# A change to a kernel

A Trainium2 kernel in raw Bass. Each change is traced through the code before it is run; then its result is given, and at the end why.

## The inputs

From the reference program:

~~~python
kernel_name = 'mk_gnn_preln_d4_gnn_r16_a83d61'
~~~

The reference program's inputs, by name, type and shape:

~~~text
x: float32 [3125, 128]
src: int32 [50000]
dst: int32 [50000]
edge_weight: float32 [50000]
L0_gnn_W0: float32 [128, 64]
L0_gnn_b0: float32 [64]
L0_gnn_W1: float32 [128, 64]
L0_gnn_b1: float32 [64]
L0_gnn_fc0: float32 [64, 1]
L0_gnn_bf0: float32 [1]
L0_gnn_fc1: float32 [64, 1]
L0_gnn_bf1: float32 [1]
L1_gnn_W_lin: float32 [128, 128]
L1_gnn_b_lin: float32 [128]
L1_gnn_W_att: float32 [256, 4]
L1_gnn_b_att: float32 [4]
L2_gnn_Wq1: float32 [128, 512]
L2_gnn_bq1: float32 [512]
L2_gnn_Wk1: float32 [128, 512]
L2_gnn_bk1: float32 [512]
L2_gnn_Wv1: float32 [128, 512]
L2_gnn_bv1: float32 [512]
L2_gnn_Ws1: float32 [128, 512]
L2_gnn_bs1: float32 [512]
L2_gnn_Wq2: float32 [512, 256]
L2_gnn_bq2: float32 [256]
L2_gnn_Wk2: float32 [512, 256]
L2_gnn_bk2: float32 [256]
L2_gnn_Wv2: float32 [512, 256]
L2_gnn_bv2: float32 [256]
L2_gnn_Ws2: float32 [512, 128]
L2_gnn_bs2: float32 [128]
L3_gnn_ln_gamma: float32 [128]
L3_gnn_ln_beta: float32 [128]
L3_gnn_W: float32 [128, 256]
L3_gnn_b: float32 [128]
~~~

## The kernel

This version passes the check below. Parts that the changes do not touch are left out, as marked.

~~~python
import concourse.bass as bass
from concourse import mybir
from contextlib import ExitStack
class Steps:
    def __init__(self, eng, sem, i, per, first=0):
        self.eng, self.sem, self.start, self.per, self.n = eng, sem, i * per + first, per, 0
    def did(self, ins):
        self.n += 1
        ins.then_inc(self.sem, 1)
    def link(self, ins):
        self.did(ins)
        self.eng.wait_ge(self.sem, self.start + self.n)
    def end(self):
        assert self.n == self.per, (self.n, self.per)
def gnn_stack(nc, a, out):
# ... lines 16 to 19 left out
    P, F = 128, 128
    N, E = x_in.shape[0], src_in.shape[0]
    NB = -(-N // P)
# ... lines 23 to 34 left out
    T = G * U
    TQ = T // 4
# ... lines 37 to 41 left out
    NG = J // HU
# ... lines 43 to 47 left out
    XH = -(-NB * (PER - 1) // HU)
    NX = XH * HU
    assert 0 < EP <= P and P * JM + EP * HU == E and CH * CB == NB and NG % NS == 0 and NG % 2 == 0 and G * U >= (E + NB * (P - 1)) // P
    ctx = ExitStack()
    with ctx:
# ... lines 53 to 86 left out
        def view(base, at, shape, dt=f32):
# ... lines 88 to 99 left out
        def carve(at, shape, dt=f32):
            return view(work, at, shape, dt)
        accf = acc[:, :, :].rearrange("p a b -> p (a b)")
# ... lines 103 to 106 left out
        ring512 = [carve(0, [2 * HU, 512]), view(accf, 0, [2 * HU, 512])]
# ... lines 108 to 116 left out
        rel_x = carve(10240, [NX])
        alpha_x = carve(10240 + NX, [NX, 4])
        window_f = carve(10240 + 5 * NX, [NX])
        window_x = carve(10240 + 6 * NX, [NX], i32)
        tile_x = carve(10240 + 7 * NX, [NX], i32)
        rel_half = carve(10240 + 8 * NX, [2, HU])
        strips_of = carve(10240 + 8 * NX + 2 * HU, [T // 2], i32)
        strips_x = carve(10240 + 8 * NX + 2 * HU + T // 2, [NX // 2], i32)
# ... lines 125 to 140 left out
        earlier = carve(7296, [2, HU * P], bf16)
# ... lines 142 to 176 left out
        pre = accf[:, 0:1 + NB * J]
# ... lines 178 to 180 left out
        fill = [accf[:, f0:f0 + TP * RW[0]], accf[:, f0 + TP * RW[0]:f0 + TP * (RW[0] + RW[1])]]
# ... lines 182 to 188 left out
        XR = 4 * P
        MASKS = 3076
        def masks(n):
            base, at = (accf, 0) if n < 2 else (bigf, 3 * NP)
            return (base[0:TQ, at:at + XR + 1], base[0:TQ, at + 514:at + 515 + XR],
                    *(base[0:TQ, at + 1028 + 512 * c:at + 1540 + 512 * c] for c in range(4)))
        tot = view(accf, 3076, [4, XR])
        pw = view(accf, 5124, [4, XR])
        run = view(accf, 7172, [4, XR])
        keyR = accf[:, 9220:9220 + XR]
        keyS = accf[:, 9732:9732 + T]
        rows = accf[:, 10148:10148 + 12 * (TQ + 1)].rearrange("p (n r) -> p n r", n=12)
        padk = accf[:, 11408:11408 + T]
        shown = carve(0, [XR, 8])
# ... lines 203 to 207 left out
        h_all, hn_all, msg_all = (accf[:, n * NP:(n + 1) * NP].rearrange("p (b f) -> p b f", f=F) for n in range(3))
        bst = view(accf, 3 * NP, [NB, 6])
        mean_var = view(accf, 3 * NP + 160, [NB, 2])
        dev, inv, shift = (accf[:, 3 * NP + 224 + 32 * n:3 * NP + 224 + 32 * n + NB] for n in range(3))
        st = sb("st", [P, 64])
        ps = ctx.enter_context(nc.psum_tensor("ps", [P, 8, 512], f32))
# ... lines 214 to 225 left out
        rest = view(accf, 12000, [NB, 4])
# ... lines 227 to 233 left out
        hT_all = accf[:, NP:2 * NP]
# ... lines 235 to 238 left out
        picks = view(bigf, 0, [4, NX])
        extra_no = view(bigf, 4 * NX, [NX])
        passed = view(bigf, 5 * NX, [4, NX])
        window_of = blk[0]
        ohw = [carve(4480, [HU * P]), carve(5504, [HU * P]), view(bigf, 0, [HU * P]), view(bigf, 22 * P * 4, [HU * P])]
        by_window = accf.rearrange("p (c j) -> p c j", j=WN)
        extras_from, extras_to, window_less_extra = (accf[:, 11408 + 416 * n:11408 + 416 * n + T] for n in range(3))
        assert T <= 416 and NX <= 128
# ... lines 247 to 286 left out
        s_gate = sem("gate")
# ... lines 288 to 312 left out
        def ph(name):
            if name not in made:
                made[name] = sem(name)
            return made[name]
# ... lines 317 to 319 left out
        SHARED = {"L0h1": "sum", "L0h2": "sum", "L3": "sum", "L2A": "dot", "L2D": "dot"}
        HALVES = G * S4
        RING = {"L0h2": 0, "L1C": HALVES, "L2A": 2 * HALVES, "L2C": 3 * HALVES, "L2D": 4 * HALVES + XH, "L2F": 5 * HALVES + XH}
        CLOSED = {"L0h1": 1, "L0h2": 2, "L1C": 3, "L2F": 4, "L3": 5}
        KEPT = {"L0h1": 1, "L1C": 2, "L2C": 3}
        SCORED = {"L1": 1, "L2A": 2, "L2D": 3}
        BANKS = [range(b, min(b + 4, NB)) for b in range(0, NB, 4)]
        NBK = len(BANKS)
        TURNED = {"n0": 0, "n1": CH + 1, "n2": CH + NBK + 2, "n3": 2 * CH + NBK + 3, "n4": 3 * CH + NBK + 4}
        ROOTS = {"n0": 0, "statistics": CH}
        NORMED = {"n1": 0, "n2": NB, "n3": 2 * NB, "n3b": 3 * NB}
        VARS = {"n1": 0, "n2": 1, "n3": 2, "n3b": 3}
        HT = {"n0": 0, "n1": CH, "n2": CH + NBK, "n3b": 2 * CH + NBK, "n4": 3 * CH + NBK}
        MM = {"n0": 0, "n1": CH + 1, "n3": CH + NBK + 1, "n4": 2 * CH + NBK + 1}
        STORED = {"n0": 0, "n2": CH + 1, "n2b": 2 * CH + 2}
        FILLED = {"n2": 0, "n2b": CH, "n3": 2 * CH}
        ROWS = {"n0": 0, "n2": 16 * CH, "n2b": 32 * CH, "n3": 48 * CH}
        FREE = {"n2": 1, "n2b": 2, "n3": 3}
        ROOTD = float(F) ** -0.5
        SORTED = {"keys_ready": 1, "degrees": 2, "bases": 3, "ends": 4}
# ... lines 340 to 345 stand in the diff
            return EARLIER.get(name, 0) * G * S4 + half_no(i, h)
        def sig(name, what):
            return ph(SHARED.get(name, name) + what)
        def credit(eng, name, what, n):
            if name not in EARLIER:
                eng.sem_inc(sig(name, what), n)
        def gathered(name, i):
            return (rounds[name] * G + i + 1) * HU * 16
        def copied(i, h):
            return (2 * (NG // 2) if h < 2 else 2 * G) * 16 + (i + 1) * 16
        def reloaded(i, h):
            return copied(G - 1, h) + (i + 1) * 16
        def extras_loaded(e):
            return reloaded(G - 1, e % S4) + (e // S4 + 1) * HU * 16
        def values_copied(i, h):
            return reloaded(G - 1, h) + -(-(XH - h) // S4) * HU * 16 + (i + 1) * 16
        def values_reloaded(i, h):
            return values_copied(G - 1, h) + (i + 1) * 16
        def kv_slots(h):
            return ring512[h // 2][:, (h % 2) * HU:(h % 2 + 1) * HU, :]
# ... lines 366 to 390 left out
        def _(sp):
# ... lines 392 to 449 left out
            def rel_rows_out(o):
                sp.wait_ge(s_rele, 2 if o == 0 else 3)
                sp.dma_start(relT_dram[o].rearrange("(q r) e -> r q e", q=4), relTs[0:TQ, :, :]).then_inc(s_relw, 16)
                if o == 0:
                    sp.dma_start(dloT_dram.rearrange("(q r) e -> r q e", q=4), dloTs[0:TQ, :, :]).then_inc(s_relw, 16)
# ... lines 455 to 475 left out
            sp.dma_start(pos_dram.rearrange("(r x) f -> r (x f)", x=XR), shown[0:TQ, :, :].rearrange("p x f -> p (x f)")).then_inc(ph("pos_written"), 16)
# ... lines 477 to 586 left out
        def _(pool):
# ... lines 588 to 602 left out
            def gate(s, n):
                pool.wait_ge(s, n)
                pool.sem_inc(s_gate, 1)
            def scatter(o):
# ... lines 607 to 621 left out
                def group(i, h, nxt, free):
                    gate(s_cp, (o * (NG - 1) + i * NS + h) * 2 + 2)
# ... lines 624 to 636 left out
                for h in range(NS):
                    gate(s_sc[h], (o + 1) * SENT[h] * HU * 16)
                pool.sem_inc(s_scd, 1)
            def gathers(name, o, table, width, landing):
# ... lines 641 to 655 left out
                def half(i, h, nxt, again):
                    gate(ph("indices"), r * G * S4 + half_no(i, h) + 1)
                    if name in RING:
                        gate(ph("ring_free"), RING[name] + half_no(i, h) + 1)
                        if name == "L2A" and not (isinstance(i, int) and i == 0):
                            gate(s_rows[h], copied(i - 1, h))
                        if name == "L2D" and not (isinstance(i, int) and i == 0):
                            gate(s_rows[h], values_copied(i - 1, h))
                        if name == "L2D" and isinstance(i, int) and i == 0 and h >= 2:
                            gate(ph("n2b_evac"), NB + 2 + (h - 1) * HU)
                    elif not (isinstance(i, int) and i == 0):
                        gate(sig(name, "_product"), nth(name, i, h) - S4 + 3)
# ... lines 668 to 679 left out
            gate(s_filled, 32)
            scatter(0)
            gate(s_rec, 16)
            gate(ph("node_rows"), ROWS["n0"] + 16 * CH)
            gate(ph("rows_ready"), 2 * NG)
            gathers("L0h1", 0, t_v0, 128, ring)
            gate(ph("v1_table"), 16)
            gathers("L0h2", 0, t_v1, 65, ring)
            scatter(1)
            gate(ph("pos_written"), 16)
            for b in range(NB):
                nc.gpsimd.indirect_dma_start(
                    node1[:, b, 4:12], None, pos_dram,
                    bass.IndirectOffsetOnAxis(ap=node_pos[:, b:b + 1], axis=0)).then_inc(s_sc[b // CB], 16)
            gate(ph("xl_table"), 16 + 16 * NS)
            gathers("L1C", 1, t_xl, 140, ring140)
            gate(ph("node_rows"), ROWS["n2"] + 16 * CH)
            gathers("L2A", 1, t_h2, F, ring)
            gate(ph("sm_turned"), 5)
            nc.gpsimd.iota(extra_no, [[1, NX]], base=0, channel_multiplier=0, allow_small_or_imprecise_dtypes=True).then_inc(ph("extra_numbers"), 1)
            gate(ph("extra_numbers"), 1)
            gate(ph("tile_cols_kept"), 1)
            for to, c in ((picks, 0), (passed, 1)):
                for q in range(4):
# ... lines 704 to 718 stand in the diff
                return v.unsqueeze(len(v.shape)).to_broadcast(list(v.shape) + [n])
            def one_hots_l2c(m, h, rel, weights, used):
                s = h % 2
                if used:
                    gate(ph("L2C_product"), (m - 4) * HU + HU)
                gate(ph("L2C_plain"), m + 1)
                nc.gpsimd.tensor_tensor(ohw[h].rearrange("p (k h j) -> p k h j", h=4, j=WN),
                                        in_window[:, s, :].rearrange("p (k j) -> p k j", j=WN).unsqueeze(2).to_broadcast([P, HU, 4, WN]),
                                        spread(weights, WN), ALU.mult).then_inc(ph("L2C_onehot"), 1)
            gate(ph("L2C_onehot"), 2)
            for h in (2, 3):
                one_hots_l2c(h, h, rel_w[:, tiles_of(0, h)], alpha[:, tiles_of(0, h), :], False)
            with pool.Fori(1, G) as i:
                for h in range(S4):
                    one_hots_l2c(half_no(i, h), h, rel_w[:, tiles_of(i, h)], alpha[:, tiles_of(i, h), :], True)
            for e in range(XH):
                at = slice(e * HU, (e + 1) * HU)
# ... lines 736 to 741 stand in the diff
        def _(dve):
            V = nc.vector
            flow = Steps(dve, ph("flow"), 0, 0)
            link = flow.link
            def bc(v, n):
                return v.unsqueeze(len(v.shape)).to_broadcast(list(v.shape) + [n])
            link(V.memset(kI, NP))
            link(V.memset(oI, NP))
            link(V.memset(wF, 0.0))
            link(V.memset(fill[0], 0.0))
            link(V.memset(fill[1], 0.0))
            V.memset(bv4[:, :, :], 0.0)
            V.memset(fill[0].rearrange("p (t w) -> p t w", w=RW[0])[:, :, 1], -1.0)
            V.memset(fill[1].rearrange("p (t w) -> p t w", w=RW[1])[:, :, 1], -1.0).then_inc(s_pad, 1)
            V.memset(x[:, NFULL, :], 0.0).then_inc(s_xz, 1)
            link(V.memset(zero_s[:, :], 0.0))
            dve.wait_ge(s_cst, 10)
            link(V.tensor_scalar(flag0, pidx[:, 0:1], float(EP), None, ALU.is_ge))
            link(V.tensor_scalar(padb[:, JM:JE], padb[:, JM:JE], flag0[:, 0:1], None, ALU.mult))
            link(V.tensor_copy(iota_s, iota_f[:, :]))
# ... lines 762 to 869 left out
            def layer_norm(s, xin, root_ready, to=hs):
# ... lines 871 to 877 left out
                s.link(V.reciprocal(st[:, 40:40 + CB], st[:, 32:32 + CB]))
# ... lines 879 to 909 left out
            with dve.Fori(0, CH) as i:
# ... lines 911 to 914 left out
                s.end()
# ... lines 916 to 933 left out
            def encode(hop, agg, dg):
# ... lines 935 to 940 left out
                link(V.reciprocal(r, t))
# ... lines 942 to 957 left out
            def statistics(stage, wait=None):
# ... lines 959 to 969 left out
                link(V.reciprocal(inv, dev))
# ... lines 971 to 1036 left out
            def windows_of_tiles():
                first_key = ps[:, 6, 0:T]
                gap, last = accf[:, 3076:3076 + T], accf[:, 3508:3508 + T]
                keyI, endI = (accf[:, 3940 + 432 * n:3940 + 432 * n + T].bitcast(i32) for n in range(2))
# ... lines 1041 to 1052 left out
            def window_tables():
                link(V.scalar_tensor_tensor(rel_w, window_of[:, :], float(-WN), keyS, ALU.mult, ALU.add))
                dve.wait_ge(ph("extra_rows"), 1)
                link(V.tensor_tensor(window_f, ps[:, 4, NX:2 * NX], extra_no, ALU.add))
                link(V.tensor_scalar(window_f, window_f, float(NWIN - 1), None, ALU.min))
                link(V.scalar_tensor_tensor(rel_x, window_f, float(-WN), ps[:, 4, 0:NX], ALU.mult, ALU.add))
                shifted, shifted_x = extras_from.bitcast(i32), extras_to[0:1, 0:NX].bitcast(i32)
                link(V.tensor_single_scalar(shifted, window_of[:, :], 2, ALU.arith_shift_right))
                link(V.scalar_tensor_tensor(window_of[:, :], shifted, float(3 * PER), window_of[:, :], ALU.mult, ALU.add))
# ... lines 1062 to 1067 left out
                link(V.tensor_copy(tile_x[0:1, :], ps[0:1, 4, 2 * NX:3 * NX]))
                dve.sem_inc(ph("extras_known"), 1)
            def softmax_keys(n, o, H):
                R = TQ
                keep, brk, lead, notlead, trail, nottrail = masks(n)
# ... lines 1073 to 1079 left out
                ky = keyR[0:R, :]
                link(V.tensor_tensor(keep[:, 1:XR], ky[:, 1:XR], ky[:, 0:XR - 1], ALU.is_equal))
                link(V.tensor_scalar(brk, keep, -1.0, BIG, ALU.add, ALU.mult))
                link(V.tensor_scalar(lead, ky, ky[:, 0:1], None, ALU.is_equal))
                link(V.tensor_scalar(notlead, lead, -1.0, BIG, ALU.add, ALU.mult))
                link(V.tensor_scalar(trail, ky, ky[:, XR - 1:XR], None, ALU.is_equal))
                link(V.tensor_scalar(nottrail, trail, -1.0, BIG, ALU.add, ALU.mult))
                (KF, KL, CONT, ONE, A1, B1, AN, BN, CNN) = (rows[0:H, k, :] for k in range(9))
# ... lines 1088 to 1091 left out
                link(V.tensor_tensor(CONT[:, 1:R], KF[:, 1:R], KL[:, 0:R - 1], ALU.is_equal))
                link(V.tensor_tensor(ONE[:, 0:R], KF[:, 0:R], KL[:, 0:R], ALU.is_equal))
                link(V.tensor_tensor(A1[:, 0:R], CONT[:, 0:R], ONE[:, 0:R], ALU.mult))
                link(V.tensor_tensor(B1[:, 0:R], CONT[:, 1:R + 1], ONE[:, 0:R], ALU.mult))
                link(V.tensor_scalar(AN[:, 0:R], A1[:, 0:R], -1.0, BIG, ALU.add, ALU.mult))
                link(V.tensor_scalar(BN[:, 0:R], B1[:, 0:R], -1.0, BIG, ALU.add, ALU.mult))
                link(V.tensor_scalar(CNN, CONT, -1.0, BIG, ALU.add, ALU.mult))
            def softmax(n, H, show):
                R = TQ
                keep, brk, lead, notlead, trail, nottrail = masks(n)
                (CONT, _, A1, B1, AN, BN, CNN, RUN, CR, DR) = (rows[0:H, k, :] for k in range(2, 12))
                dve.sem_inc(ph("sm_scores"), 1)
                back = slice(None, None, -1)
                def spread(h):
                    link(V.tensor_tensor_scan(tot[0:R, h, back], brk[:, 1:XR + 1][:, back], run[0:R, h, back], -BIG, ALU.add, ALU.max))
                for h in range(H):
                    dve.wait_ge(ph("sm_turned"), (0, 4, 8)[n] + h + 1)
                    link(V.tensor_tensor_scan(run[0:R, h, :], brk[:, 0:XR], ps[0:R, h, :], -BIG, ALU.add, ALU.max))
                    spread(h)
                dve.sem_inc(ph("sm_local"), 1)
                mf, ml = ps[0:H, 5, 3 * P:3 * P + R], ps[0:H, 5, 2 * P:2 * P + R]
                dve.wait_ge(ph("sm_row_ends"), 2 * n + 1)
                link(V.tensor_tensor_scan(RUN[:, 0:R], AN[:, 0:R], ml, -BIG, ALU.add, ALU.max))
                link(V.memset(CR[:, 0:1], -BIG))
                link(V.tensor_tensor(CR[:, 1:R], RUN[:, 0:R - 1], CNN[:, 1:R], ALU.add))
                link(V.tensor_tensor_scan(RUN[:, 0:R][:, back], BN[:, 0:R][:, back], mf[:, back], -BIG, ALU.add, ALU.max))
                link(V.memset(DR[:, R - 1:R], -BIG))
                link(V.tensor_tensor(DR[:, 0:R - 1], RUN[:, 1:R], CNN[:, 1:R], ALU.add))
                dve.sem_inc(ph("sm_carry"), 1)
                dve.wait_ge(ph("sm_carried"), 2 * n + 1)
                for h in range(H):
                    mx_h = shown[0:R, :, h] if show else tot[0:R, h, :]
# ... lines 1124 to 1132 stand in the diff
                dve.wait_ge(ph("sm_row_ends"), 2 * n + 2)
                link(V.tensor_tensor_scan(RUN[:, 0:R], A1[:, 0:R], ml, 0.0, ALU.mult, ALU.add))
                link(V.memset(CR[:, 0:1], 0.0))
                link(V.tensor_tensor(CR[:, 1:R], RUN[:, 0:R - 1], CONT[:, 1:R], ALU.mult))
                link(V.tensor_tensor_scan(RUN[:, 0:R][:, back], B1[:, 0:R][:, back], mf[:, back], 0.0, ALU.mult, ALU.add))
# ... lines 1138 to 1156 stand in the diff
            records(1)
            def looked_up(name, i, h):
                v = looked[:, h % 2, :].rearrange("p (k f) -> p k f", f=4)
                dve.wait_ge(sig(name, "_looked"), half_no(i, h) + 3)
                V.tensor_reduce(v, ps[:, 7, 0:HU * 12].rearrange("p (k c f) -> p k f c", c=3, f=4), AX,
                                ALU.add).then_inc(ph(name + "_read"), 1)
                dve.wait_ge(ph(name + "_read"), half_no(i, h) + 2)
                return v
            def messages_first(i, h):
                s = h % 2
                dve.wait_ge(ph("L1C_looked"), half_no(i, h) + 1)
                rel_one_hots("L1C", i, h, ohTb[:, s, :]).then_inc(ph("rel_used"), 1)
                dve.wait_ge(ph("L1C_product"), half_no(i, h) + 1)
                one_hots(oh[:, s * HU:(s + 1) * HU, :], 1, i, h).then_inc(ph("L1C_onehot"), 1)
            def messages(i, h):
                s = Steps(dve, ph("L1C_dve"), i, 5 * S4)
                s.n = 5 * h
                pl = looked_up("L1C", i, h)
                dve.wait_ge(s_gath[h], gathered("L1C", i))
                z = zE[:, h % 2, :, :]
# ... lines 1177 to 1266 left out
            def of_extras(e):
                at = slice(e * HU, (e + 1) * HU)
                return HALVES + e, e % 2, rel_x[:, at], alpha_x[:, at, :], e % S4, strips_x, e * QU
            def windows_at(table, first):
                top = (NB - 1) * 4 * PER + PER - 1
                why = "strips are node numbers over 32, at most the last block's last, in pairs"
                pairs = nc.values_load_multi_w_load_instructions(
                    table[0:1, ds(first, QU)], engines=[mybir.EngineType.DVE], min_val=0, max_val=top * STRIP + top,
                    skip_runtime_bounds_check_because=why)[1]
                low = [nc.s_assert_within(v & (STRIP - 1), 0, top, skip_runtime_bounds_check_because=why) for v in pairs]
                return [w for v, l in zip(pairs, low) for w in (l, v // STRIP)]
            def values_l2c(now, later, nxt, windows):
                m, s, _, _, _, table, first = now
                windows = windows or windows_at(table, first)
                to_come = None
                for k in range(HU):
                    part = by_window[:, ds(windows[k], 4, PER), :]
                    V.lower_ap(part)
                    dve.wait_ge(ph("L2C_product"), m * HU + k + 1)
                    dve.wait_ge(ph("L2C_added"), m * HU + k + HU)
                    V.tensor_tensor(part, part, ps[:, k, 0:4 * WN].rearrange("p (h j) -> p h j", j=WN), ALU.add).then_inc(ph("L2C_added"), 1)
                    if k == HU - 2 and nxt:
                        to_come = windows_at(nxt[5], nxt[6])
# ... lines 1290 to 1303 stand in the diff
                    windows = values_l2c(of_tiles(i, h), of_tiles(i, h + 2) if h < 2 else of_tiles(i + 1, h - 2),
                                         of_tiles(i, h + 1) if h < S4 - 1 else None, windows)
            windows = None
            for h in range(S4):
                windows = values_l2c(of_tiles(G - 1, h), of_tiles(G - 1, h + 2) if h < 2 else of_extras(h - 2),
                                     of_tiles(G - 1, h + 1) if h < S4 - 1 else of_extras(0), windows)
            for e in range(XH):
                windows = values_l2c(of_extras(e), of_extras(e + 2) if e < XH - 2 else None, of_extras(e + 1) if e < XH - 1 else None, windows)
            dve.wait_ge(ph("L2C_added"), T + NX + HU)
            dve.sem_inc(ph("kept"), 1)
            dve.wait_ge(ph("wl2"), 144)
            link(V.tensor_scalar(bl2[:, 0:256], bl2[:, 0:256], ROOTD, None, ALU.mult))
            dve.sem_inc(ph("node_stored"), 1)
            for i in range(CH):
                for b in range(CB):
                    n = i * CB + b
                    dve.wait_ge(ph("n2b_mm"), n + 1)
                    if b == 0 and i >= 2:
                        dve.wait_ge(ph("node_stored"), STORED["n2b"] + i)
                    V.tensor_tensor(kv[i % 2][:, b, :], ps[:, 6 * (n % 2), :], bl2[:, 256:768],
                                    ALU.add).then_inc(ph("n2b_evac"), 1)
# ... lines 1325 to 1377 left out
            link(V.reciprocal(sums[:, :, 2], sums[:, :, 1]))
            link(V.reciprocal(sums[:, :, 3], sums[:, :, 0]))
# ... lines 1380 to 1430 left out
        def _(act):
            A = nc.scalar
            act.sem_inc(ph("counts_kept"), 2)
            def keep_counts(o):
                act.wait_ge(ph("keyT_turned"), o + 1)
                A.activation(loTs[0:JQ, :, :].rearrange("p q e -> p (q e)"), ps[0:JQ, 7, :], ACT.Copy).then_inc(ph("keyT_copied"), 1)
                with act.Fori(0, NG // 2) as i:
                    for s in (0, 1):
                        act.wait_ge(ph("counted"), o * NG + i * 2 + s + 3)
                        A.activation(counts[:, :, ds(i * 2 * HU + s * HU, HU)],
                                     ps[:, 4 + s, 0:HU * NB].rearrange("p (k b) -> p b k", b=NB), ACT.Copy).then_inc(ph("counts_kept"), 1)
            def high_bases(o):
                act.wait_ge(ph("sort_steps"), SORTED["bases"] + o * 4)
                with act.Fori(0, NG // 2) as i:
                    for s in (0, 1):
                        act.wait_ge(ph("found"), o * NG + i * 2 + s + 1)
                        A.activation(base_hi[:, s, :].rearrange("p (k b) -> p k b", b=NB), bases_of(i, s),
                                     ACT.Copy).then_inc(ph("base_high"), 1)
# ... lines 1449 to 1452 left out
            with act.Fori(0, CH) as i:
# ... lines 1454 to 1457 left out
                A.activation(hT, psf[:, 0:CN], ACT.Copy).then_inc(ph("node_hT"), 1)
                act.wait_ge(ph("node_mm"), MM["n0"] + i + 2)
                act.wait_ge(ph("node_stored"), STORED["n0"] + i + 1)
                A.activation(vs.rearrange("p b f -> p (b f)"), psf[:, 1024:1024 + CN], ACT.Copy).then_inc(ph("n0_evac"), 1)
# ... lines 1462 to 1465 left out
            A.activation(relTs[0:TQ, :, :].rearrange("p q e -> p (q e)"), ps[0:TQ, 7, :], ACT.Copy).then_inc(s_rele, 1)
            act.wait_ge(s_relp, 2)
            A.activation(dloTs[0:TQ, :, :].rearrange("p q e -> p (q e)"), ps[0:TQ, 6, :], ACT.Copy).then_inc(s_rele, 1)
            act.wait_ge(s_w0, 128)
            for hop in (0, 1):
                act.wait_ge(ph("l0e_sum"), hop + 1)
                A.activation(l0_small[:, 4, 0:NB], l0_small[:, 3, 0:NB], ACT.Sigmoid,
                             bias=bf_b[:, hop:hop + 1]).then_inc(ph("l0e_gate"), 1)
            act.wait_ge(s_wt, NWT * 16)
            act.wait_ge(s_wT, 1)
            A.activation(wqT[:, :, :].rearrange("p h f -> p (h f)"), ps[:, 7, :], ACT.Copy, scale=ROOTD)
            A.activation(wkT[:, :, 0:F], ps[:, 6, :].rearrange("p (h f) -> p h f", h=4), ACT.Copy)
            A.activation(bq1T[:, :], bq1T[:, :], ACT.Copy, scale=ROOTD)
            A.activation(wlinT, ps[:, 5, 256:384], ACT.Copy)
            A.activation(w3T[:, :, :].rearrange("p a b -> p (a b)"), ps[:, 5, 0:256], ACT.Copy).then_inc(s_wTe, 1)
            act.wait_ge(s_wT, 2)
            three = ps[:, 7, 0:387].rearrange("p (h f) -> p h f", f=129)
            A.activation(qk_w[:, 0:384].rearrange("p (h f) -> p h f", f=F), three[:, :, 0:F], ACT.Copy)
            A.activation(qk_w[:, 384:512], ps[:, 6, 0:F], ACT.Copy)
            A.activation(qk_b[:, 0:3], three[:, :, F], ACT.Copy)
            A.activation(qk_b[:, 3:4], ps[:, 6, F:129], ACT.Copy)
            A.activation(qk_rows[:, 0:3, :].rearrange("p h f -> p (h f)"), ps[:, 5, 0:387], ACT.Copy)
            A.activation(watt[:, :], ps[:, 6, 258:266], ACT.Copy)
            A.activation(att_rows[:, :], ps[:, 6, 266:274], ACT.Copy)
            A.activation(qk_rows[:, 3, :], ps[:, 6, 129:258], ACT.Copy).then_inc(s_wTe, 1)
            def root(stage):
                act.wait_ge(ph("node_stats"), VARS[stage] * 2 + 1)
                A.activation(dev, dev, ACT.Sqrt).then_inc(ph("node_root"), 1)
                act.wait_ge(ph("node_stats"), VARS[stage] * 2 + 2)
            def norm(stage, i, to, what, x_):
                for b in range(i * CB, (i + 1) * CB):
                    A.activation(to[:, b, :], x_[:, b, :], what, bias=shift[:, b:b + 1], scale=inv[:, b:b + 1]).then_inc(ph("node_normed"), 1)
            root("n1")
            for i in range(CH):
                norm("n1", i, h_all, ACT.Relu, x)
            for n, bank in enumerate(BANKS):
                act.wait_ge(ph("node_turned"), TURNED["n1"] + n + 2)
                part = slice(bank[0] * P, (bank[-1] + 1) * P)
                A.activation(hT_all[:, part], psf[:, part], ACT.Copy).then_inc(ph("node_hT"), 1)
            def softmax_keys(n, H):
                act.wait_ge(ph("sm_keys_turned"), n + 1)
                A.activation(keyR[0:TQ, :], ps[0:TQ, 4, :], ACT.Copy).then_inc(ph("sm_keys_copied"), 1)
                act.wait_ge(ph("sm_ends_turned"), n + 1)
                A.activation(rows[0:H, 0, 0:TQ], ps[0:H, 5, 0:TQ], ACT.Copy)
                A.activation(rows[0:H, 1, 0:TQ], ps[0:H, 5, P:P + TQ], ACT.Copy).then_inc(ph("sm_ends_copied"), 1)
            def softmax(n, H, show, factor=1.0):
                if n == 1:
# ... lines 1513 to 1527 stand in the diff
            act.wait_ge(s_relw, 32)
            A.activation(relTs[0:TQ, :, :].rearrange("p q e -> p (q e)"), ps[0:TQ, 7, :], ACT.Copy).then_inc(s_rele, 1)
            def exp_l1c(i, h):
                act.wait_ge(ph("L1C_dve"), half_no(i, h) * 5 + 3)
                A.activation(pE[:, h % 2, :, 0:4], zE[:, h % 2, :, :], ACT.Exp).then_inc(ph("L1C_exp"), 1)
            each_half(act, exp_l1c)
            def keep_h2(i):
                act.wait_ge(ph("node_normed"), NORMED["n2"] + (i + 1) * CB)
                act.sem_inc(ph("node_filled"), 1)
                act.wait_ge(ph("node_turned"), TURNED["n2"] + i + 2)
                A.activation(h2T[:, i * CN:(i + 1) * CN], psf[:, 0:CN], ACT.Copy).then_inc(ph("node_hT"), 1)
            root("n2")
            norm("n2", 0, h_all, ACT.Relu, x)
            for i in range(CH):
                if i + 1 < CH:
                    norm("n2", i + 1, h_all, ACT.Relu, x)
                keep_h2(i)
            def sum_heads(i, h):
                s = h % 2
                m = half_no(i, h)
                act.wait_ge(sig("L2A", "_scored"), m + 1)
                for k in range(HU):
                    act.wait_ge(sig("L2A", "_multiplied"), m * HU + k + 5)
                    for hd in (2, 3):
                        q = prod[:, k % 4, hd * P:(hd + 1) * P]
                        ins = A.activation(q, q, ACT.Copy, accum_out=aS[:, s * HU + k, hd:hd + 1])
# ... lines 1554 to 1558 left out
            def plain_l2c(m, s, rel):
                act.wait_ge(ph("L2C_onehot"), m - 1)
                A.activation(rel_half[:, s, :], rel, ACT.Copy).then_inc(ph("L2C_rel"), 1)
                act.wait_ge(ph("L2C_rel"), m - 1)
                for k in range(HU):
                    A.activation(in_window[:, s, k * WN:(k + 1) * WN], iota_f[:, 0:WN], ACT.Square, bias=rel_half[:, s, k:k + 1],
                                 scale=-1.0).then_inc(ph("L2C_square"), 1)
                act.wait_ge(ph("L2C_square"), (m - 1) * HU)
                A.activation(in_window[:, s, :], in_window[:, s, :], ACT.Relu, bias=one_column[:, 0:1], scale=-1.0).then_inc(ph("L2C_plain"), 1)
# ... lines 1568 to 1575 left out
            def keep_flags(i):
                act.wait_ge(ph("n2b_fl"), i + 1)
                A.activation(flT[0:12, i % 2, :], psf[0:12, 1024:1024 + CN], ACT.Copy).then_inc(ph("n2b_flT"), 1)
            act.wait_ge(ph("kept"), KEPT["L2C"])
            keep_flags(0)
            for i in range(CH):
                for h in range(4):
                    act.wait_ge(ph("n2b_o"), i * 4 + h + 1)
                    at = 2048 - 1024 * (h % 2)
                    A.activation(acc[:, i * CB:(i + 1) * CB, h * P:(h + 1) * P], psf[:, at:at + CN].rearrange("p (b f) -> p b f", f=P),
                                 ACT.Relu, bias=bs1T[:, h:h + 1]).then_inc(ph("n2b_h1"), 1)
# ... lines 1587 to 1593 left out
            def scale_l2f(i, h):
# ... lines 1595 to 1598 left out
                for k in range(HU):
                    v = ring256[:, h * HU + k, 0:F]
                    A.activation(v, v, ACT.Copy, scale=relw[:, s, k, 1:2]).then_inc(ph("L2F_scaled"), 1)
# ... lines 1602 to 1608 left out
            for i in range(CH):
                act.wait_ge(ph("node_turned"), TURNED["n3"] + i + 2)
                A.activation(h2T[:, i * CN:(i + 1) * CN], psf[:, 0:CN], ACT.Copy).then_inc(ph("node_hT"), 1)
            for i in range(CH):
                act.wait_ge(ph("node_turned"), TURNED["n4"] + i + 2)
                A.activation(h2T[:, i * CN:(i + 1) * CN], psf[:, 2048 * (i % 2):2048 * (i % 2) + CN], ACT.Copy).then_inc(ph("node_hT"), 1)
        @block.tensor
        def _(pe):
# ... lines 1617 to 1637 left out
            def find(o):
# ... lines 1639 to 1659 left out
                end = NG // 2 - 1
# ... lines 1661 to 1663 left out
                with pe.Fori(0, end) as i:
# ... lines 1665 to 1668 left out
                add_up(end, 1)
# ... lines 1670 to 1720 left out
            def rel_transpose(v, bank):
                for q in range(4):
                    last = M.transpose(ps[0:TQ, bank, q * P:(q + 1) * P], v[:, q * TQ:(q + 1) * TQ], ident[:, :])
# ... lines 1724 to 1794 left out
            def softmax_keys(n, H):
                pe.wait_ge(ph("sm_keys"), n + 1)
                for q in range(4):
                    last = M.transpose(ps[0:TQ, 4, q * P:(q + 1) * P], keyS.rearrange("p (r q) -> p r q", q=4)[:, :, q], ident[:, :])
# ... lines 1799 to 1802 left out
                M.transpose(ps[0:H, 5, 0:TQ], keyR[0:TQ, 0:1].to_broadcast([TQ, H]), ident[0:TQ, 0:TQ])
                M.transpose(ps[0:H, 5, P:P + TQ], keyR[0:TQ, XR - 1:XR].to_broadcast([TQ, H]), ident[0:TQ, 0:TQ]).then_inc(ph("sm_ends_turned"), 1)
            def softmax(n, H, show):
                pe.wait_ge(ph("sm_scores"), n + 1)
                for h in range(H):
                    for q in range(4):
                        last = M.transpose(ps[0:TQ, h, q * P:(q + 1) * P], alpha[:, :, h].rearrange("p (r q) -> p r q", q=4)[:, :, q], ident[:, :])
                    last.then_inc(ph("sm_turned"), 1)
                if n == 1:
                    pe.wait_ge(ph("extras_counted"), 1)
                    for c, row in enumerate((extras_from, extras_to, window_less_extra)):
                        for q in range(4):
                            last = M.transpose(ps[0:TQ, 4, c * 4 + q:c * 4 + q + 1], row[0:1, :].rearrange("p (r q) -> p r q", q=4)[:, :, q],
                                               ident[0:1, 0:1])
                    last.then_inc(ph("tile_cols_turned"), 1)
                for part in (0, 1):
                    pe.wait_ge(ph("sm_local"), 2 * n + part + 1)
                    M.transpose(ps[0:H, 5, 2 * P:2 * P + TQ], tot[0:TQ, 0:H, XR - 1], ident[0:TQ, 0:TQ])
                    M.transpose(ps[0:H, 5, 3 * P:3 * P + TQ], tot[0:TQ, 0:H, 0], ident[0:TQ, 0:TQ]).then_inc(ph("sm_row_ends"), 1)
                    pe.wait_ge(ph("sm_carry"), 2 * n + part + 1)
                    M.transpose(ps[0:TQ, 6, 0:H], rows[0:H, 10, 0:TQ], ident[0:H, 0:H])
                    M.transpose(ps[0:TQ, 6, 8:8 + H], rows[0:H, 11, 0:TQ], ident[0:H, 0:H]).then_inc(ph("sm_carried"), 1)
                    if n == 1 and part == 0:
                        pe.wait_ge(ph("picks_made"), 1)
                        for c, of in enumerate((lambda q: keyR[0:TQ, q * P:(q + 1) * P],
                                                lambda q: tile_cols[0:TQ, 2, q:q + 1].to_broadcast([TQ, P]),
                                                lambda q: tile_no[0:TQ, q:q + 1].to_broadcast([TQ, P]))):
                            for q in range(4):
                                last = M.matmul(ps[:, 4, c * NX:(c + 1) * NX], of(q), picks[0:TQ, q, :], start=q == 0, stop=q == 3)
                        last.then_inc(ph("extra_rows"), 1)
                if not show:
                    for h in range(H):
# ... lines 1835 to 1843 stand in the diff
                pe.wait_ge(ph("rel_used"), rel_rounds[name] * G * S4 + half_no(i, h) + 3)
                pe.wait_ge(ph(name + "_read"), half_no(i, h) + 1)
                table = node12[:, :, :, :].rearrange("p b c f -> p b (c f)")
                for k in range(HU):
                    last = M.matmul(ps[:, 7, k * 12:(k + 1) * 12].unsqueeze(1), one_hots[:, h % 2, k * P:(k + 1) * P],
                                    table[:, ds(blocks[k], 1), :], start=True, stop=True)
                last.then_inc(sig(name, "_looked"), 1)
            def blocks_of(o, i, h):
                return loaded_blocks(mybir.EngineType.PE, o, i, h)
            pe.wait_ge(ph("rel_ready"), 2)
            rel_transpose(relF, 7)
            pe.wait_ge(s_rele, 3)
            pe.wait_ge(ph("sums_zero"), 2)
            for what in ("_product", "_looked"):
                pe.sem_inc(ph("L1C" + what), 2)
            pe.sem_inc(ph("L1C_read"), 1)
            open_sums(7, True)
            def look_c(i, h):
                look_up("L1C", i, h, blocks_of(1, i, h), ohTb)
            def sums_c(i, h):
# ... lines 1864 to 1890 left out
                for b in range(CB):
                    nodes = h2T[:, i * CN + b * P:i * CN + (b + 1) * P]
                    M.matmul(ps[:, 7, b * 4:(b + 1) * 4], nodes, qk_b[:, :], start=True, stop=True)
                    M.matmul(ps[:, 2 + b, :], nodes, qk_w[:, :], start=True, stop=True).then_inc(ph("n2_qk"), 1)
            pe.wait_ge(ph("stage_free"), FREE["n2"])
            pe.sem_inc(ph("L2A_read"), 1)
            pe.sem_inc(sig("L2A", "_looked"), 2)
            pe.sem_inc(ph("L2A_summed"), 4)
            pe.sem_inc(sig("L2A", "_multiplied"), 4)
            pe.sem_inc(sig("L2A", "_reduced"), 4)
            def queries_l2a(i, h):
                s = h % 2
                m = half_no(i, h)
                blocks = blocks_of(1, i, h)
                pe.wait_ge(ph("rel_used"), rel_rounds["L2A"] * G * S4 + m + 3)
                for k in range(HU):
                    pe.wait_ge(sig("L2A", "_multiplied"), m * HU + k + 1)
                    M.matmul(ps[:, k % 4, :].unsqueeze(1), ohT[:, s, k * P:(k + 1) * P], big[:, ds(blocks[k], 1), :],
                             start=True, stop=True).then_inc(sig("L2A", "_q"), 1)
                look_up("L2A", i, h, blocks, ohTq)
            softmax_keys(1, 4)
            each_half(pe, queries_l2a)
            softmax(1, 4, False)
            pe.sem_inc(ph("L2C_added"), HU)
            def values_l2c(m, h, loaded):
                pe.wait_ge(s_rows[h], loaded)
                pe.wait_ge(ph("L2C_onehot"), m + 1)
                for k in range(HU):
                    pe.wait_ge(ph("L2C_added"), m * HU + k + 1)
                    M.matmul(ps[:, k, 0:4 * WN], ring[:, h * HU + k, :], ohw[h][:, k * P:(k + 1) * P],
                             start=True, stop=True).then_inc(ph("L2C_product"), 1)
            each_half(pe, lambda i, h: values_l2c(half_no(i, h), h, reloaded(i, h)))
            for e in range(XH):
                values_l2c(HALVES + e, e % S4, extras_loaded(e))
            def turn_flags(i):
                for b in range(CB):
                    last = M.transpose(psf[0:12, 1024 + b * P:1024 + (b + 1) * P], flags[:, i * CB + b, :], ident[:, :])
                last.then_inc(ph("n2b_fl"), 1)
            def by_heads(n, to, weights):
                for h in range(4):
                    last = M.matmul(to, acc[:, n, h * P:(h + 1) * P], weights(h), start=h == 0, stop=h == 3)
                return last
            pe.wait_ge(ph("n2b_ready"), 1)
            pe.wait_ge(ph("kept"), KEPT["L2C"])
            turn_flags(0)
            pe.wait_ge(ph("wl2"), 144)
# ... lines 1937 to 2041 left out
~~~

## The check

Each version is built for the chip and then run in the instruction-level simulator with its race detector on. The run must end, and the outputs must be finite and agree with the reference within bounds. A version can fail by a data race, a semaphore race, a deadlock, NaN or inf, wrong values, a read of memory that it has not written, or a refusal by the build. The simulator fills memory that was never written with NaN and refuses most reads of bytes that still belong to an earlier tile.

## Change 1, to the kernel above

~~~diff
--- before.py
+++ after.py
@@ -340,6 +340,16 @@
         SENT = [NG // NS - (h == NS - 1) for h in range(NS)]
         VALUES = [2 * SENT[g] * HU * 16 + CB * 16 for g in range(NS)]
         assert NS == CH
+        HEADS = (4, 4, 2)
+        def softmax_order(H):
+            late = [step for h in range(H) for step in ([("merged", h)] + ([("inverse", h - 1)] if h else []))]
+            return [("shifted", h) for h in range(H)] + late + [("inverse", H - 1)]
+        def sm_step(n, what, h):
+            return sum(len(softmax_order(H)) for H in HEADS[:n]) + softmax_order(HEADS[n]).index((what, h)) + 1
+        def sm_made(n, what, h):
+            return 2 * sum(HEADS[:n]) + (HEADS[n] if what == "safe" else 0) + h + 1
+        def sm_turned_back(n, h, extras=False):
+            return 8 + h + 1 if n == 2 else 2 * h + 1 + extras
         def half_no(i, h):
             return i * S4 + h
         def nth(name, i, h):
@@ -704,15 +714,29 @@
                     nc.gpsimd.tensor_scalar(to[0:TQ, q, :], extra_no[0:TQ, :], tile_cols[0:TQ, c, q:q + 1], None, ALU.is_ge).then_inc(ph("extra_numbers"), 1)
             gate(ph("extra_numbers"), 9)
             nc.gpsimd.tensor_tensor(picks[0:TQ, :, :], picks[0:TQ, :, :], passed[0:TQ, :, :], ALU.subtract).then_inc(ph("picks_made"), 1)
+            def weights_of(n, h):
+                gate(ph("sm_steps"), sm_step(n, "inverse", h))
+                nc.gpsimd.tensor_tensor(pw[0:TQ, h, :], pw[0:TQ, h, :], tot[0:TQ, h, :], ALU.mult).then_inc(ph("sm_weights"), 1)
             gate(ph("sm_carried"), 4)
+            for at, end in ((0, 1028), (1540, 2052), (2564, 3076), (7172, 9732)):
+                nc.gpsimd.memset(accf[:, at:end], 0.0)
+            nc.gpsimd.memset(accf[:, 10148:11408], 0.0).then_inc(ph("L2C_zeroed"), 1)
+            for h in range(4):
+                weights_of(1, h)
+                if h:
+                    gate(ph("sm_returned"), sm_turned_back(1, h - 1, True))
+                    nc.gpsimd.memset(tot[:, h - 1, :], 0.0)
+                    nc.gpsimd.memset(pw[:, h - 1, :], 0.0).then_inc(ph("L2C_zeroed"), 1)
+            gate(ph("sm_steps"), sm_step(1, "merged", 3))
+            for at in (1028, 2052):
+                nc.gpsimd.memset(accf[:, at:at + 512], 0.0)
+            gate(ph("sm_weights"), 4)
+            nc.gpsimd.memset(tot[:, 3, :], 0.0)
             gate(ph("extras_known"), 1)
-            for at, end in ((0, 1028), (1540, 2052), (2564, 3076)):
+            for at, end in ((9732, 10148), (11408, NB * 512)):
                 nc.gpsimd.memset(accf[:, at:end], 0.0)
-            nc.gpsimd.memset(accf[:, 7172:NB * 512], 0.0).then_inc(ph("L2C_zeroed"), 1)
-            for h in range(3):
-                gate(ph("sm_returned"), h + 1)
-                nc.gpsimd.memset(tot[:, h, :], 0.0)
-                nc.gpsimd.memset(pw[:, h, :], 0.0).then_inc(ph("L2C_zeroed"), 1)
+            gate(ph("sm_returned"), sm_turned_back(1, 3, True))
+            nc.gpsimd.memset(pw[:, 3, :], 0.0).then_inc(ph("L2C_zeroed"), 1)
             gate(ph("sm_back"), 4)
             gate(ph("extras_back"), 4)
             def spread(v, n):
@@ -736,6 +760,8 @@
                 one_hots_l2c(HALVES + e, e % S4, rel_x[:, at], alpha_x[:, at, :], True)
             gate(ph("node_rows"), ROWS["n2b"] + 16 * CH)
             gathers("L2D", 1, t_kv, 512, None)
+            for h in range(2):
+                weights_of(2, h)
             gate(ph("node_rows"), ROWS["n3"] + 16 * CH)
             gathers("L3", 1, t_h3, F, ring)
         @block.vector
@@ -1124,9 +1150,9 @@
                     link(V.scalar_tensor_tensor(tot[0:R, h, :], notlead, ps[0:R, 6, h:h + 1], tot[0:R, h, :], ALU.add, ALU.max))
                     link(V.scalar_tensor_tensor(mx_h, nottrail, ps[0:R, 6, 8 + h:9 + h], tot[0:R, h, :], ALU.add, ALU.max))
                     link(V.tensor_tensor(pw[0:R, h, :], ps[0:R, h, :], mx_h, ALU.subtract))
-                    dve.sem_inc(ph("sm_shifted"), 1)
+                    dve.sem_inc(ph("sm_steps"), 1)
                 for h in range(H):
-                    dve.wait_ge(ph("sm_exp"), (0, 4, 8)[n] + h + 1)
+                    dve.wait_ge(ph("sm_made"), sm_made(n, "exp", h))
                     link(V.tensor_tensor_scan(run[0:R, h, :], keep[:, 0:XR], pw[0:R, h, :], 0.0, ALU.mult, ALU.add))
                     spread(h)
                 dve.sem_inc(ph("sm_local"), 1)
@@ -1138,19 +1164,22 @@
                 link(V.memset(DR[:, R - 1:R], 0.0))
                 link(V.tensor_tensor(DR[:, 0:R - 1], RUN[:, 1:R], CONT[:, 1:R], ALU.mult))
                 dve.sem_inc(ph("sm_carry"), 1)
+                dve.wait_ge(ph("sm_carried"), 2 * n + 2)
+                def merge(h):
+                    link(V.scalar_tensor_tensor(tot[0:R, h, :], lead, ps[0:R, 6, h:h + 1], tot[0:R, h, :], ALU.mult, ALU.add))
+                    link(V.scalar_tensor_tensor(tot[0:R, h, :], trail, ps[0:R, 6, 8 + h:9 + h], tot[0:R, h, :], ALU.mult, ALU.add))
+                    dve.sem_inc(ph("sm_steps"), 1)
+                def inverse(h):
+                    dve.wait_ge(ph("sm_made"), sm_made(n, "safe", h))
+                    link(V.reciprocal(shown[0:R, :, 4 + h] if show else tot[0:R, h, :], tot[0:R, h, :]))
+                    dve.sem_inc(ph("sm_steps"), 1)
+                for h in range(H):
+                    merge(h)
+                    if h:
+                        inverse(h - 1)
+                inverse(H - 1)
                 if n == 1:
                     window_tables()
-                dve.wait_ge(ph("sm_carried"), 2 * n + 2)
-                for h in range(H):
-                    link(V.scalar_tensor_tensor(tot[0:R, h, :], lead, ps[0:R, 6, h:h + 1], tot[0:R, h, :], ALU.mult, ALU.add))
-                    link(V.scalar_tensor_tensor(tot[0:R, h, :], trail, ps[0:R, 6, 8 + h:9 + h], tot[0:R, h, :], ALU.mult, ALU.add))
-                    link(V.tensor_scalar(tot[0:R, h, :], tot[0:R, h, :], 1e-16, None, ALU.add))
-                    if show:
-                        link(V.reciprocal(shown[0:R, :, 4 + h], tot[0:R, h, :]))
-                    else:
-                        link(V.reciprocal(tot[0:R, h, :], tot[0:R, h, :]))
-                        link(V.tensor_tensor(pw[0:R, h, :], pw[0:R, h, :], tot[0:R, h, :], ALU.mult))
-                        dve.sem_inc(ph("sm_weights"), 1)
             softmax_keys(0, 0, 4)
             softmax(0, 4, True)
             dve.sem_inc(ph("scored"), 1)
@@ -1290,14 +1319,11 @@
                 dve.sem_inc(ph("ring_free"), 1)
                 return to_come
             dve.wait_ge(ph("sm_back"), 4)
-            dve.wait_ge(ph("extras_back"), 4)
             for h in (0, 1):
                 plain_one_hots(*of_tiles(0, h)[0:3])
                 weighted_one_hots(*of_tiles(0, h)[0:2], *of_tiles(0, h)[3:5])
-            dve.wait_ge(ph("sm_returned"), 4)
-            for at in (1028, 2052, 4612, 6660):
-                link(V.memset(accf[:, at:at + 512], 0.0))
-            dve.wait_ge(ph("L2C_zeroed"), 4)
+            dve.wait_ge(ph("extras_back"), 4)
+            dve.wait_ge(ph("L2C_zeroed"), 5)
             with dve.Fori(0, G - 1) as i:
                 windows = None
                 for h in range(S4):
@@ -1513,15 +1539,19 @@
                     act.wait_ge(ph("tile_cols_turned"), 1)
                     A.activation(tile_cols[0:TQ, :, :].rearrange("p c q -> p (c q)"), ps[0:TQ, 4, 0:12], ACT.Copy).then_inc(ph("tile_cols_kept"), 1)
                 for h in range(H):
-                    act.wait_ge(ph("sm_shifted"), (0, 4, 8)[n] + h + 1)
-                    A.activation(pw[0:TQ, h, :], pw[0:TQ, h, :], ACT.Exp).then_inc(ph("sm_exp"), 1)
+                    act.wait_ge(ph("sm_steps"), sm_step(n, "shifted", h))
+                    A.activation(pw[0:TQ, h, :], pw[0:TQ, h, :], ACT.Exp).then_inc(ph("sm_made"), 1)
+                for h in range(H):
+                    act.wait_ge(ph("sm_steps"), sm_step(n, "merged", h))
+                    A.activation(tot[0:TQ, h, :], tot[0:TQ, h, :], ACT.Copy, bias=1e-16).then_inc(ph("sm_made"), 1)
                 if not show:
                     for h in range(H):
-                        act.wait_ge(ph("sm_returned"), (0, 0, 4)[n] + h + 1)
-                        if n == 1:
-                            A.activation(alpha_x[:, :, h], ps[:, h, T:T + NX], ACT.Copy).then_inc(ph("extras_back"), 1)
+                        act.wait_ge(ph("sm_returned"), sm_turned_back(n, h))
                         A.activation(alpha[:, :, h].rearrange("p (r q) -> p q r", q=4),
                                      ps[:, h, 0:T].rearrange("p (q r) -> p q r", q=4), ACT.Copy, scale=factor).then_inc(ph("sm_back"), 1)
+                        if n == 1:
+                            act.wait_ge(ph("sm_returned"), sm_turned_back(n, h, True))
+                            A.activation(alpha_x[:, :, h], ps[:, 5 + 2 * (h % 2), 0:NX], ACT.Copy).then_inc(ph("extras_back"), 1)
             softmax_keys(0, 4)
             softmax(0, 4, True)
             act.wait_ge(s_relp, 3)
@@ -1835,9 +1865,13 @@
                         pe.wait_ge(ph("sm_weights"), (0, 0, 4)[n] + h + 1)
                         for q in range(4):
                             last = M.transpose(ps[:, h, q * TQ:(q + 1) * TQ], pw[0:TQ, h, q * P:(q + 1) * P], ident[0:TQ, 0:TQ])
-                        for q in range(4 if n == 1 else 0):
-                            last = M.matmul(ps[:, h, T:T + NX], pw[0:TQ, h, q * P:(q + 1) * P], picks[0:TQ, q, :], start=q == 0, stop=q == 3)
                         last.then_inc(ph("sm_returned"), 1)
+                        if n == 1:
+                            if h >= 2:
+                                pe.wait_ge(ph("extras_back"), h - 1)
+                            for q in range(4):
+                                last = M.matmul(ps[:, 5 + 2 * (h % 2), 0:NX], pw[0:TQ, h, q * P:(q + 1) * P], picks[0:TQ, q, :], start=q == 0, stop=q == 3)
+                            last.then_inc(ph("sm_returned"), 1)
             softmax_keys(0, 4)
             softmax(0, 4, True)
             def look_up(name, i, h, blocks, one_hots):
~~~

### Trace

1. Hunks in order.
- Constants: `softmax_order`, `sm_step`, `sm_made` and `sm_turned_back` give counts for `sm_steps`, `sm_made` and `sm_returned`.
- Pool: `weights_of` multiplies `pw` by `tot` for calls 1 and 2. The zeroing of `accf` is cut into smaller pieces, and `L2C_zeroed` gets new increments.
- Pool: `weights_of(2, h)` is placed after the L2D gathers.
- Vector: `sm_shifted` becomes `sm_steps`, and `sm_exp` becomes `sm_made`.
- Vector: `merge` and `inverse` replace the last loop, and `window_tables()` moves behind them.
- Vector: the `extras_back` wait moves below the first one-hots. The `sm_returned` wait and four memsets go away.
- Scalar: it adds 1e-16 in place on `tot`, and copies the extras from banks 5 and 7.
- Tensor: the extras matmuls move from bank `h`, columns `T:T+NX`, to bank `5 + 2 * (h % 2)`, with a second `sm_returned` increment per head.

2. Do the `sm_steps` counts agree? Vector increments per call: H shifted, then merged 0, merged 1, inverse 0, merged 2, inverse 1, merged 3, inverse 2, inverse 3. For H=4 that is 12, and call 1 starts at 12. `sm_step(1, "inverse", 0)` = 12 + index 6 + 1 = 19. Vector has then done 4 shifted, merged 0, merged 1 and inverse 0, which is 7, so 19. The last, inverse 3, is 24. Call 2 has H=2: shifted 25 and 26, merged 27 and 28, inverse 29 and 30. These match.

3. `sm_made`: Scalar does H exps, then H safes. For call 1 the base is 8: exps 9 to 12, safes 13 to 16. Vector waits for `sm_made(1,"safe",0)` = 8+4+0+1 = 13. For call 2 the base is 16. Could there be a cycle? Safe 0 needs merged 0. Merged 0 needs `sm_carried` 4, which needs only exps and scans. Inverse 3 needs safe 3, which needs merged 3, issued earlier. There is no cycle. `show` increments as well, so call 0 also leaves 12 and 8.

4. Operands: the Pool multiply has both inputs and its output in `accf`, which is SBUF, so the PSUM ban does not apply. ACTIVATE computes `func(scale * in + bias)`, so Copy with bias 1e-16 adds the value that the removed `tensor_scalar` added. The extras output is fp32 of NX ≤ 128 columns, inside one bank.

5. Zeroing coverage: keep and brk take 0:1027, lead 1028:1540, notlead 1540:2052, trail 2052:2564, nottrail 2564:3076. `tot` is 3076:5124, `pw` 5124:7172, `run` 7172:9220, keyR 9220:9732, keyS from 9732, rows 10148:11408. The pieces cover 0 to NB*512 with no gap. Is each piece free?
- keep, brk, notlead, nottrail, run and rows are last used before `sm_carry` 4 or by the transposes that signal `sm_carried` 4.
- keyR is last read by the `extra_rows` matmuls, which precede `sm_carried` 4 on Tensor.
- lead and trail wait for merged 3.
- keyS and the range from 11408 wait for `extras_known`, signalled at the end of `window_tables`.

6. `tot[:, h-1]` and `pw[:, h-1]` wait for `sm_turned_back(1, h-1, True)` = 2(h-1)+2. For h=1 that is 2, reached after head 0's extras matmul. Head 3's `tot` waits for `sm_weights` 4, and its `pw` for 8. `L2C_zeroed` receives 1 + 3 + 1 = 5, and Vector waits for 5. The last inc comes behind every earlier memset on Pool, and an instruction completes when all cores are done. Vector's adds wait on it, so they cannot meet a zeroing.

7. `sm_returned`: call 1 gives transposes 1, 3, 5, 7 and extras 2, 4, 6, 8. Call 2 gives 9 and 10, and `8 + h + 1` matches. `sm_weights` gives 4 from call 1, then 5 and 6. In call 2 the Pool multiplies follow all L2D gathers, which feed those scores, and precede the `node_rows` gate for n3, so Pool is free to issue them.

8. Banks 5 and 7 before the extras: bank 5 holds `ml` and `mf`, last read by Vector before `sm_carry` 4. Tensor's write of bank 5 follows `sm_weights` 1, which follows that. Bank 7 held the L2A look-up, read before the scores. `window_tables` reads bank 4, which no returned head touches. Between heads, h=2 waits for `extras_back` 1 and h=3 for 2, so neither bank is overwritten early inside the loop.

9. Who holds off the next writer of banks 5 and 7? Tensor goes on to `values_l2c`, which writes `ps[:, k, 0:4 * WN]` for k in range(HU). `ohw` has f32 carves at 4480 and 5504, 1024 elements apart for HU*128. QU pairs, `L2C_added` steps and the eight banks fit HU = 8 too, although its definition is left out. So k = 5 and k = 7 write banks 5 and 7.

10. Trip m=0 on Tensor waits for `s_rows[0]`, for `L2C_onehot` ≥ 1, and per k for `L2C_added` ≥ k+1. Tensor itself issues `pe.sem_inc(ph("L2C_added"), HU)`, so at k=7 the need of 8 is already met. No Vector add is needed.

11. `L2C_onehot` 1 comes from Vector's one-hots for `of_tiles(0, 0)`. Before the change those stood behind both `sm_back` 4 and `extras_back` 4. Now only `dve.wait_ge(ph("sm_back"), 4)` precedes them. On Scalar the order for h=3 is: wait `sm_returned` 7, copy bank 3 with `sm_back` 4, wait `sm_returned` 8, copy bank 7 with `extras_back` 4. So `sm_back` 4 is signalled before bank 7's last read is issued.

12. Bank 5: its last read is h=2's extras copy, ahead of `sm_back` 4 in Scalar's strict FIFO, so that one is covered. Bank 7 is not: Scalar's read `ps[:, 7, 0:NX]` and Tensor's m=0, k=7 matmul into bank 7 have no chain between them. Could Pool supply one? Pool's `extras_back` gate precedes only one-hots for m=2 onward. Could Scalar's `plain_l2c`? It serves m from 2, and Pool's gate of `L2C_plain` ≥ 3 shows that Vector makes the first two. Vector's later `extras_back` wait stands after both one-hots. SP's reload lines are left out; the printed count `reloaded` names no extras.

13. The pair is a write after read of the same bytes, and also a bank × quadrant conflict, which the Trainium skill's PSUM page says the hardware neither arbitrates nor stalls. If the write won, `alpha_x` for head 3 would hold wrong weights; on a usual schedule the copy is early and the values survive, yet the accesses stay unordered.

14. Weighing: counts, zeroing and operands hold, and no cycle was found. The moved `extras_back` wait leaves Scalar's last extras copy from bank 7 unordered with Tensor's first L2C group. The race detector is expected to report this first. The remaining doubt is the hidden value of HU and the hidden SP and one-hot lines.

Verdict before the run: it fails with a data race (chance of passing: 22 in 100).

### Result

The version failed with a data race.

~~~text
PsumBankConflict: PSUM bank conflict (core 0): PE WRITE(ps) and the earlier Activation READ(ps) both use PSUM bank 7, partitions 0-31, and nothing orders them: the earlier instruction is Activation instruction #1214 and engine PE is only synchronized with Activation instructions through #1213.
Prior Instruction I-12315 : ACT Activation wait:S[sm_returned]>=8 out=[dt.float32@work_set+10323:[[11264, 128], [4, 80]]] in=[dt.float32@ps_set+3584:[[4096, 128], [1, 80]], 0, 1, 0] func=ActivationFunctionType.Copy  update:S[extras_back]++1
Current Instruction I-17717 :  PE Matmult wait:S[L2C_added]>=R[PE_tmp_17714] out=[dt.float32@ps_set+3584:[[4096, 128], [1, 128]]] in=[dt.float32@work_set+5376:[[11264, 128], [1, 128]], dt.float32@work_set+896:[[11264, 128], [1, 128]]] start_tensor_calc=True stop_tensor_calc=True tile_size=(128, 128) tile_position=(0, 0)  update:S[L2C_product]++1
~~~

## Trying a fix

Steps 11 and 12 found this: #1214 is Scalar's head 3 copy (`sm_returned` 8, bank 7), while the k=7 `Matmult` is ordered only through #1213, likely the `sm_back` 4 copy. Tensor must see `extras_back` 4; waiting there leaves Vector's earlier one-hots in place.

~~~diff
--- before.py
+++ after.py
@@ -1946,4 +1946,5 @@
             each_half(pe, queries_l2a)
             softmax(1, 4, False)
+            pe.wait_ge(ph("extras_back"), 4)
             pe.sem_inc(ph("L2C_added"), HU)
             def values_l2c(m, h, loaded):
~~~

All four extras copies now complete before Tensor issues any L2C matmul, so banks 5 and 7 are both released. Scalar's fourth copy needs only `sm_returned` 8, which Tensor has already issued in `softmax(1, 4, False)`, so no cycle arises. `extras_back` receives exactly four increments. The remaining risk is a later fault hidden by this stop, in the zeroing pieces or in call 2's `weights_of`, where parts are left out. Chance of passing: 85 in 100.

The patched version passed the check.

The pass confirms that waiting for `extras_back` 4 on Tensor cures the race, while Vector's first one-hots stay ahead of Vector's own `extras_back` wait. The patched version was not run on a chip. The wait stands before k=0, though only k=7 writes bank 7, so it also orders k=0 to 6 behind the copy, which they do not need. The run tested the other hunks only together, so none is proven alone.

## Why change 1 failed

A new writer of a PSUM bank × quadrant on another engine needs a chain from the completion of its last reader, or of a later compute instruction or drain in that reader's in-order queue. Before the change both of Vector's waits, `sm_back` and `extras_back`, stood ahead of the first one-hots and so protected Tensor's first group. Scalar also copied each head's extras ahead of that head's `sm_back` copy. The change reversed that order and moved the `extras_back` wait, so `sm_back` 4 no longer covers head 3's extras.

On a chip (not run) head 3's extras may be overwritten before they reach `alpha_x`. The Trainium skill's PSUM page adds that such an overlap raises an error and can return wrong data.

The trace in hindsight. The first verdict, a data race, was right. Steps 10, 11 and 12 decided it and hold. One detail of step 3 is false: `sm_carried` 4 does not need only exps and scans, since Tensor also waits for `picks_made` between the two parts. That signal does not depend on the second part, so the finding of no cycle stands.

The recounts hold: `sm_step(1, "inverse", 0)` = 19, `L2C_zeroed` = 1 + 3 + 1 = 5, and head 3's extras raise `sm_returned` to 8.

The failing run settles the doubt of step 9, since k=7 exists, and shows that no left-out SP or one-hot line ordered the pair. Step 8 still rests partly on left-out L2A reads, though the patched version's pass reports no conflict there. Step 13's "on a usual schedule the copy is early" fits the failing run, whose report calls the Activation read the earlier one; for a chip it is a guess that no run shows.

To carry over. When a result moves to another PSUM bank and a wait on its reader is moved later, find the next writer of the new bank and check that its chain of waits starts at the last reader's increment or at a later one on a compute instruction or a drain of that reader's in-order engine. An earlier increment from the same engine is not enough.
